# A change to a kernel

A Trainium2 kernel in raw Bass. Each change is traced through the code before it is run; then its result is given, and at the end why.

## The inputs

From the reference program:

~~~python
kernel_name = 'mk_perceiver_d2_seqx_r4_5500a8'
~~~

The reference program's inputs, by name, type and shape:

~~~text
x: float32 [8, 64, 256]
ctx_768: float32 [8, 1601, 192]
L0_xattn_Wq: float32 [256, 256]
L0_xattn_bq: float32 [256]
L0_xattn_Wk: float32 [192, 256]
L0_xattn_bk: float32 [256]
L0_xattn_Wv: float32 [192, 256]
L0_xattn_bv: float32 [256]
L0_xattn_Wo: float32 [256, 256]
L0_xattn_bo: float32 [256]
L0_xattn_ln_gamma: float32 [256]
L0_xattn_ln_beta: float32 [256]
L0_attn_gamma: float32 [256]
L0_attn_w_q: float32 [256, 1024]
L0_attn_w_kv: float32 [256, 2048]
L0_attn_null_kv: float32 [16, 4, 64]
L0_attn_q_scale: float32 [64]
L0_attn_k_scale: float32 [64]
L0_attn_w_out: float32 [1024, 256]
L0_ffn_ln_w: float32 [256]
L0_ffn_ln_b: float32 [256]
L0_ffn_router_w: float32 [256, 8]
L0_ffn_gate_w: float32 [8, 256, 512]
L0_ffn_up_w: float32 [8, 256, 512]
L0_ffn_down_w: float32 [8, 512, 256]
L0_ffn_sh_gate: float32 [256, 512]
L0_ffn_sh_up: float32 [256, 512]
L0_ffn_sh_down: float32 [512, 256]
L1_xattn_g_x: float32 [256]
L1_xattn_b_x: float32 [256]
L1_xattn_g_c: float32 [192]
L1_xattn_b_c: float32 [192]
L1_xattn_Wq: float32 [256, 1024]
L1_xattn_Wk: float32 [192, 1024]
L1_xattn_Wv: float32 [192, 1024]
L1_xattn_Wo: float32 [1024, 256]
L1_attn_Wq: float32 [256, 1024]
L1_attn_Wk: float32 [256, 1024]
L1_attn_Wv: float32 [256, 1024]
L1_attn_W_pre_th: float32 [16, 16]
L1_attn_W_post_th: float32 [16, 16]
L1_attn_mem_k: float32 [16, 4, 64]
L1_attn_mem_v: float32 [16, 4, 64]
L1_attn_head_scale_params: float32 [1, 16, 1, 1]
L1_attn_Wg: float32 [256, 1024]
L1_attn_bg: float32 [1024]
L1_attn_Wo: float32 [1024, 256]
L1_ffn_gate_w: float32 [8, 256]
L1_ffn_w1: float32 [8, 1024, 256]
L1_ffn_w2: float32 [8, 256, 1024]
~~~

## The kernel

This version passes the check below. Parts that the changes do not touch are left out, as marked.

~~~python
from contextlib import ExitStack
import concourse.bass as bass
from concourse import mybir
F32 = mybir.dt.float32
F16 = mybir.dt.float16
U32 = mybir.dt.uint32
ALU = mybir.AluOpType
ACT = mybir.ActivationFunctionType
AX = mybir.AxisListType
P = 128
B, N, D = 8, 64, 256
TOK = B * N
TT = TOK // P
DC = D // P
M, CD = 1601, 192
KT = -(-M // P)
MP = KT * P
TAIL = M - (KT - 1) * P
CB = CD - P
H = 16
E = 8
# ... lines 22 to 25 left out
        self.sem, self.names, self.said = sem, names.split(), 0
# ... lines 27 to 30 left out
    def at(self, name, turn=0):
        return turn * len(self.names) + self.names.index(name) + 1
class Count:
    def __init__(self, sem, each, primed=0):
        self.sem, self.each, self.primed = sem, each, primed
    def at(self, turn, k):
        return turn * self.each + (k + 1 + self.primed)
def wait_apart(eng, sem, value, spare):
    eng.wait_ge(sem, value)
    eng.sem_inc(spare, 1)
def norm_steps(tag):
    return f"{tag}_stats {tag}_aggr {tag}"
def layer_norm(dve, steps, roots, tag, dst, src, work, beside=None):
    stats, aggr, rstd = work
    for t in range(TT):
        ins = dve.bn_stats(stats[:, t, :], src[:, t, :])
# ... lines 47 to 49 left out
        ins = dve.bn_aggr(aggr[:, t, :], stats[:, t, :])
# ... lines 51 to 55 left out
        ins = dve.tensor_scalar(dst[:, t, :], src[:, t, :], aggr[:, t, 0:1], rstd[:, t:t + 1],
                                ALU.subtract, ALU.mult)
# ... lines 58 to 66 left out
class Core:
    def __init__(self, nc, ctx, dram):
# ... lines 69 to 71 left out
        self.spare = nc.alloc_semaphore(name="spare")
# ... lines 73 to 76 left out
        self.ident16 = sb("ident16", [P, P], F16)
# ... lines 78 to 84 left out
    def sem(self, name):
        self.sems.append(self.nc.alloc_semaphore(name=name))
        return self.sems[-1]
# ... lines 88 to 94 left out
def stage_load(core):
    nc, d = core.nc, core.dram
    loaded, made = core.sem("load_loaded"), core.sem("load_made")
# ... lines 98 to 117 left out
def stage_norm(core, tag, inner, prefetch, pool_beside=None, act_beside=None, dve_beside=None):
    nc, d = core.nc, core.dram
    gamma, beta, keep = inner or (None, None, False)
    with ExitStack() as ctx:
        sb = lambda name, shape, dt=F32: ctx.enter_context(nc.sbuf_tensor(f"{tag}_{name}", shape, dt))
        g, b = sb("gamma", [P, DC]), sb("beta", [P, DC])
        psT = ctx.enter_context(nc.psum_tensor(f"{tag}_psT", [P, DC, TOK], F32))
# ... lines 125 to 183 left out
class NextNorm:
    def __init__(self, core, tag, inner=None):
        self.core = core
# ... lines 187 to 193 left out
        self.turned, self.taken = core.sem(f"{tag}_turned"), core.sem(f"{tag}_taken")
# ... lines 195 to 225 left out
    def take(self, act, t, ps):
        act.wait_ge(self.turned, t + 1)
        to = self.core.yT[:, :, t * P:(t + 1) * P]
        if self.loads and t == 0:
            act.wait_ge(self.loaded, 16 * self.loads)
        for c in range(DC if self.loads else 0):
            scale = self.core.next_gamma[:, c:c + 1]
            if self.beta:
                ins = act.activation(to[:, c, :], ps[:, c * P:(c + 1) * P], ACT.Identity, scale=scale,
                                     bias=self.core.next_beta[:, c:c + 1])
            else:
                ins = act.activation(to[:, c, :], ps[:, c * P:(c + 1) * P], ACT.Copy, scale=scale)
        if not self.loads:
            ins = act.activation(to, ps.rearrange("p (c n) -> p c n", n=P), ACT.Copy)
        ins.then_inc(self.taken, 1)
# ... lines 241 to 246 left out
        self.core, W = core, H * 64
# ... lines 248 to 260 left out
        self.core, self.router, self.weights = core, router, weights
# ... lines 262 to 273 left out
        which = e - self.SHARED if e >= self.SHARED else E
# ... lines 275 to 277 left out
class L1CrossWeights:
    def __init__(self, core):
        self.core, W = core, H * 64
        self.raw = core.region[:, 0:KT * CD].rearrange("p (n k) -> p n k", k=CD)
        at = KT * CD
# ... lines 283 to 285 left out
        self.ct = core.region[:, at:at + KT * 3 * P].bitcast(F16).rearrange("p (s n k) -> p s n k", s=2, n=KT)
        at += KT * 3 * P
        self.c5 = core.region[0:65, at:at + KT * P].bitcast(F16).rearrange("p (s n k) -> p s n k", s=2, n=KT)
        self.SPLIT = 7
        self.loaded = core.kept_sem("l1x_loaded")
        self.raw_loaded = [core.kept_sem(f"l1x_raw_loaded{k}") for k in range(2)]
    def load_context(self, sp, j, part):
        tiles = slice(0, self.SPLIT) if part == 0 else slice(self.SPLIT, KT)
        sp.dma_start(self.raw[:, tiles, :], self.core.dram["c_ctx"][j, :, :].rearrange("(n p) k -> p n k", p=P)[:, tiles, :])\
            .then_inc(self.raw_loaded[part], 16)
# ... lines 296 to 303 left out
        self.core, W = core, H * 64
# ... lines 305 to 311 left out
def stage_l0_cross(core, norm, coming, after):
    nc, d = core.nc, core.dram
    HD = D // H
# ... lines 315 to 317 left out
    VW = 2 * HD
# ... lines 319 to 321 left out
    with ExitStack() as ctx:
        sb = lambda name, shape, dt=F32: ctx.enter_context(nc.sbuf_tensor(f"l0x_{name}", shape, dt))
        sem = lambda name: core.sem(f"l0x_{name}")
# ... lines 325 to 341 left out
        c5 = sb("c5", [P, MP], F16)
# ... lines 343 to 351 left out
        NC = len(CHUNKS)
        of_chunk = lambda k: slice(CHUNKS[k][0] * P, CHUNKS[k][1] * P)
        nth = lambda b, k: b * NC + k + 1
# ... lines 355 to 362 left out
        def load_chunk(sp, b, k):
            cols, src = of_chunk(k), d["c_ctxT"][b, :, :]
# ... lines 365 to 367 left out
        def prefetch(sp):
            sp.dma_start(wq[:, :, :], d["L0_xattn_Wq"].rearrange("(c p) n -> p c n", p=P)).then_inc(loaded, 16)
            sp.dma_start(rows[0:1, 0, :], d["L0_xattn_bq"].partition_broadcast(1)).then_inc(loaded, 16)
            for j, (w, b) in enumerate((("L0_xattn_Wk", "L0_xattn_bk"), ("L0_xattn_Wv", "L0_xattn_bv"))):
                cols = slice(j * D, (j + 1) * D)
# ... lines 373 to 398 left out
        def split_hiA(eng, b, k):
            cols = of_chunk(k)
# ... lines 401 to 403 left out
        with ExitStack() as pctx, nc.Block() as block:
            psP = pctx.enter_context(nc.psum_tensor("l0x_psP", [P, 2, 2 * D], F32))
            psS = pctx.enter_context(nc.psum_tensor("l0x_psS", [P, 2, 2, 512], F32))
            psO = pctx.enter_context(nc.psum_tensor("l0x_psO", [P, 512], F32))
            psN = pctx.enter_context(nc.psum_tensor("l0x_psN", [P, 512], F32))
            psM = psN[:, D:2 * D]
            @block.sync
            def _(sp):
# ... lines 412 to 423 left out
                for k, q in enumerate(quarters):
                    src = d["c_l0x_wo"].rearrange("(k t p) h n -> t h p k n", t=2, p=HD)[k // 2, k % 2]
# ... lines 426 to 438 left out
            def _(pool):
                def split_loA(b, k):
                    cols = of_chunk(k)
# ... lines 442 to 487 left out
            def _(pe):
                def project(g):
# ... lines 490 to 496 left out
                    keys, out = slice(n * P, (n + 1) * P), psP[:, g % 2, :]
# ... lines 498 to 512 left out
                def score(g):
# ... lines 514 to 518 left out
                    for c in range(DC):
                        cols = slice(c * P, (c + 1) * P)
# ... lines 521 to 526 left out
                def weigh(g):
                    b, n = divmod(g, KT)
                    s, keys = g % 2, P if n < KT - 1 else TAIL
# ... lines 530 to 603 left out
            def _(act):
                def split_hiB(b, k):
                    cols = of_chunk(k)
# ... lines 607 to 617 left out
                def exp(g):
                    act.wait_ge(rnorms, g + 1)
                    if g >= 2:
                        act.wait_ge(weighed, g - 1)
                    act.wait_ge(scored, g + 1)
                    act.activation(e32[:, g % 2, :], psS[:, g % 2, :, :].rearrange("p a n -> p (a n)"), ACT.Exp,
                                   scale=rn[:, g % 2:g % 2 + 1]).then_inc(exped, 1)
# ... lines 625 to 644 left out
            def _(dve):
                def split_loB(b, k):
                    cols = of_chunk(k)
# ... lines 648 to 831 left out
def stage_l0_self(core, ready, coming, after):
# ... lines 833 to 840 left out
    with ExitStack() as ctx:
        sb = lambda name, shape, dt=F32: ctx.enter_context(nc.sbuf_tensor(f"l0a_{name}", shape, dt))
        sem = lambda name: core.sem(f"l0a_{name}")
# ... lines 844 to 847 left out
        nv, which = sb("nv", [2 * H, W]), sb("which", [2 * H, NN])
# ... lines 849 to 859 left out
        turned, qT_taken, kT_taken = sem("turned"), sem("qT_taken"), sem("kT_taken")
# ... lines 861 to 872 left out
        with nc.Block() as block:
# ... lines 874 to 994 left out
                pe.wait_ge(setup.sem, setup.at("which"))
# ... lines 996 to 1028 left out
            def _(act):
# ... lines 1030 to 1052 left out
                def exp(i, g):
                    act.wait_ge(soft.sem, soft.at("shifted", 2 * i + g))
                    act.activation(e[:, g, :, :], s[:, g, :, :], ACT.Exp).then_inc(exped, 1)
# ... lines 1056 to 1188 left out
def stage_experts(core, ready, coming, after, tag, chunks, gated, keep_top):
    nc, d = core.nc, core.dram
    FIRST = (2 if gated else 1) * DC * P
    WC = FIRST + D
    UN, SUB, RING = ready.UN, ready.SUB, ready.RING
    SHARED = 1 if gated else 0
    ND = (TOK - 1) * keep_top // P
# ... lines 1196 to 1200 left out
    with ExitStack() as ctx:
        sb = lambda name, shape, dt=F32: ctx.enter_context(nc.sbuf_tensor(f"{tag}_{name}", shape, dt))
        sem = lambda name: core.sem(f"{tag}_{name}")
# ... lines 1204 to 1207 left out
        iota, low, rise, full = sb("iota", [P, E]), sb("low", [P, E]), sb("rise", [P, E]), sb("full", [P, 3])
        before = sb("before", [P, E + 1, E * 3])
        nth = sb("nth", [P, ND, E])
        zeros = sb("zeros", [1, 512], F16)
        logits = sb("logits", [P, TT, E])
        best, index = sb("best", [P, TT, 8]), sb("index", [P, TT, 8], U32)
# ... lines 1214 to 1236 left out
        if gated:
# ... lines 1238 to 1240 left out
            sh, sl = sb("sh", [P, chunks, WC], F16), sb("sl", [P, chunks, WC], F16)
# ... lines 1242 to 1246 left out
        rows_loaded, made, zeroed = sem("rows_loaded"), sem("made"), sem("zeroed")
# ... lines 1248 to 1284 left out
        with ExitStack() as pctx, nc.Block() as block:
# ... lines 1286 to 1331 left out
            def _(pe):
# ... lines 1333 to 1364 left out
                def gather(j):
                    q, cols = j // 2, slice(j % 2 * P, j % 2 * P + P)
# ... lines 1367 to 1571 left out
            def _(dve):
# ... lines 1573 to 1664 left out
                    dve.wait_ge(act_s.sem, act_s.at("exp"))
# ... lines 1666 to 1737 left out
                if gated:
                    for c in range(DC):
                        dve.wait_ge(x_hi, c + 1)
                        dve.tensor_tensor(xl[:, c, :], core.yT[:, c, :], xh[:, c, :], ALU.subtract).then_inc(x_lo, 1)
# ... lines 1742 to 1813 left out
def stage_l1_self(core, ready, coming, after):
# ... lines 1815 to 1823 left out
    with ExitStack() as ctx:
        sb = lambda name, shape, dt=F32: ctx.enter_context(nc.sbuf_tensor(f"l1a_{name}", shape, dt))
        sem = lambda name: core.sem(f"l1a_{name}")
# ... lines 1827 to 1848 left out
        turned, qT_taken, kT_taken = sem("turned"), sem("qT_taken"), sem("kT_taken")
# ... lines 1850 to 1863 left out
        with nc.Block() as block:
            @block.sync
            def _(sp):
# ... lines 1867 to 1874 left out
                for slot in range(4):
                    sp.dma_start(v[N:J, slot, :], d["c_mem_v"][0:NM, :, :].rearrange("m h k -> m (h k)")).then_inc(mv_loaded, 16)
# ... lines 1877 to 1899 left out
            def _(pe):
# ... lines 1901 to 1925 left out
                def turn(i, a):
# ... lines 1927 to 1929 left out
                    elif i >= 2:
                        pe.wait_ge(added, i - 1)
                        if i >= 3:
                            pe.wait_ge(after.taken, i - 2)
# ... lines 1934 to 1936 left out
                    ins.then_inc(turned, 1)
# ... lines 1938 to 1990 left out
                def turn_next(t):
                    if t >= 1:
                        pe.wait_ge(after.taken, t)
# ... lines 1994 to 2040 left out
            def _(act):
                def take_qk(i, a):
# ... lines 2043 to 2045 left out
                    act.activation(qk[:, a, :, :].rearrange("p h k -> p (h k)"), ps, ACT.Copy).then_inc(qk_taken, 1)
                def take_v(i):
# ... lines 2048 to 2050 left out
                    act.activation(v_rows[:, :], psA[:, 0:2, :].rearrange("p a n -> p (a n)"), ACT.Copy).then_inc(v_taken, 1)
# ... lines 2052 to 2055 left out
                def take_qT(i):
                    act.wait_ge(turned, 2 * i + 1)
                    act.activation(qT[:, :, :], psA_blocks[:, 0:PR, :], ACT.Copy).then_inc(qT_taken, 1)
                def take_kT(i):
                    act.wait_ge(turned, 2 * i + 2)
                    act.activation(kT[:, :, :, 0:N], psA_blocks[:, PR:2 * PR, :].rearrange("p r (b q) -> p r b q", q=N), ACT.Copy)\
                       .then_inc(kT_taken, 1)
                def take_scores(i, k):
                    act.wait_ge(scored, 2 * i + k + 1)
                    act.activation(sT[:, k, :, 0:PR].rearrange("j q h -> j h q"),
                                   psB[0:J, 2 * k, :].rearrange("j (h q) -> j h q", q=N), ACT.Copy).then_inc(s_even, 1)
                def take_rows(i, k):
                    act.wait_ge(in_rows, 2 * i + k + 1)
                    act.activation(by_two(r, k), rows_of(k), ACT.Copy).then_inc(r_taken, 1)
                def exp(i, k):
                    n = 2 * i + k
                    act.wait_ge(soft.sem, soft.at("shifted", n))
                    act.activation(e[:, k, :, :], s[:, k, :, :], ACT.Exp, scale=-1.0).then_inc(exped, 1)
                def take_back(i, k):
                    act.wait_ge(mixed_back, 2 * i + k + 1)
                    act.activation(aT[:, k, :, 0:N // 2].rearrange("j h q -> j q h"),
                                   psB[0:J, 2 * k, :].rearrange("j (q h) -> j q h", h=H), ACT.Copy).then_inc(a_first, 1)
# ... lines 2078 to 2238 left out
class Bank:
    def __init__(self, ps, filled, taken, names, banks=1):
        self.ps, self.filled, self.taken, self.names, self.banks = ps, filled, taken, names, banks
    def bank(self, name):
        return self.ps[:, self.names.index(name) % self.banks, :]
    def full(self, name, turn=0):
# ... lines 2245 to 2251 stand in the diff
def stage_l1_cross(core, ready, coming, after):
    nc, d = core.nc, core.dram
    DH = 64
    W = H * DH
    PR = H // 2
    HN = H * N
    G = HN // P
    VW = CD + 1
    SCALE = float(DH) ** -0.5
    halves = [slice(0, N), slice(N, P)]
    def tiles(k):
# ... lines 2263 to 2270 stand in the diff
        aA, aB = sb("aA", [P, B, G, P]), sb("aB", [P, B, G, CB])
        gcol, bcol, gscale = sb("gcol", [P, 2]), sb("bcol", [P, 2]), sb("gscale", [P, 2])
        lctx = ctx.enter_context(ExitStack())
        lsb = lambda name, shape, dt=F32: sb(name, shape, dt, lctx)
        qAh, qAl = lsb("qAh", [P, B, HN], F16), lsb("qAl", [P, B, HN], F16)
        qSB = lsb("qSB", [P, B, HN], F16)
        q5 = lsb("q5", [DH + 1, B, HN], F16)
        w_loaded = sem("w_loaded")
        raw, SPLIT, raw_loaded, load_context = ready.raw, ready.SPLIT, ready.raw_loaded, ready.load_context
        stats, aggr, rstd = lsb("stats", [P, KT, 6]), lsb("aggr", [P, KT, 2]), lsb("rstd", [P, KT])
        statted, aggred = Count(sem("statted"), KT), Count(sem("aggred"), KT)
        eps_added, rooted = Count(sem("eps_added"), KT), Count(sem("rooted"), KT)
        zeroed = Count(sem("zeroed"), KT)
        def stage0(dve, m, j):
            dve.wait_ge(raw_loaded[m >= SPLIT], j * 16 + 16)
            dve.bn_stats(stats[:, m, :], raw[:, m, :]).then_inc(statted.sem, 1)
            wait_apart(dve, statted.sem, statted.at(j, m), core.spare)
            dve.bn_aggr(aggr[:, m, :], stats[:, m, :]).then_inc(aggred.sem, 1)
        def stage1(dve, m, j):
            dve.wait_ge(rooted.sem, rooted.at(j, m))
            dve.tensor_scalar(raw[:, m, :], raw[:, m, :], aggr[:, m, 0:1], rstd[:, m:m + 1],
                              ALU.subtract, ALU.mult).then_inc(zeroed.sem, 1)
        def root(pool, m, j):
            wait_apart(pool, aggred.sem, aggred.at(j, m), core.spare)
            pool.tensor_scalar(rstd[:, m:m + 1], aggr[:, m, 1:2], EPS, None, ALU.add).then_inc(eps_added.sem, 1)
            pool.wait_ge(eps_added.sem, eps_added.at(j, m))
            pool.tensor_tensor(rstd[:, m:m + 1], rstd[:, m:m + 1], core.minus_half[:, 0:1], ALU.pow)\
# ... lines 2298 to 2304 stand in the diff
        e32 = core.y[:, :, :].rearrange("p a n -> p (a n)").rearrange("p (c n) -> p c n", c=2)
        eh, el = lsb("eh", [P, 2, HN], F16), lsb("el", [P, 2, HN], F16)
        rden = lsb("rden", [P, G])
        c_hi, c_lo = Count(sem("c_hi"), KT), Count(sem("c_lo"), KT)
        topped, shifted = Count(sem("topped"), 1), Count(sem("shifted"), 1)
        scored = Count(sem("scored"), 2 * KT)
        exped, e_split = Count(sem("exped"), 2 * KT, 2), Count(sem("e_split"), 2 * KT, 2)
        weighed = Count(sem("weighed"), KT, 2)
        rdenned, out_taken = Count(sem("rdenned"), 1), Count(sem("out_taken"), 1, 1)
        made = sem("made")
        qT = aA[:, 0:B // 2, :, :].rearrange("p b g w -> p (b g w)").rearrange("p (r n) -> p r n", n=TOK)
        with ExitStack() as pctx, nc.Block() as block:
            bank = lambda what, n: pctx.enter_context(nc.psum_tensor(f"l1x_{what}_first", [P, n, 512], F32))
            psF = bank("psF", 4)
            bT = Bank(bank("psT", 2), sem("T_filled_first"), sem("T_taken_first"), [f"t{m}" for m in range(KT)] + ["sh1"], 2)
            bM = Bank(bank("psM", 2), sem("M_filled_first"), sem("M_taken_first"),
                      [f"m{m}.{c}" for c in range(2) for m in range(KT)] + ["sh0"], 2)
# ... lines 2322 to 2326 left out
            nth = lambda pr, odd, ab: 4 * pr + 2 * odd + ab + 1
            @block.sync
            def _(sp):
                for columns, name in ((gcol, "L1_xattn_g_c"), (bcol, "L1_xattn_b_c")):
                    values = d[name].rearrange("(k o) -> k o", o=1)
                    sp.dma_start(columns[:, 0:1], values[0:P, :]).then_inc(w_loaded, 16)
                    for half in halves:
                        sp.dma_start(columns[half, 1:2], values[P:CD, :]).then_inc(w_loaded, 16)
                sp.wait_ge(c_lo.sem, c_lo.at(0, SPLIT - 1))
                load_context(sp, 1, 0)
                sp.wait_ge(c_lo.sem, c_lo.at(0, KT - 1))
                load_context(sp, 1, 1)
            @block.gpsimd
            def _(pool):
                for first, end in ((0, SPLIT), (SPLIT, KT)):
# ... lines 2342 to 2347 left out
            @block.tensor
            def _(pe):
                def turn_tile(m):
# ... lines 2351 to 2359 stand in the diff
                    pe.wait_ge(q_hi, nth(4 * c + 3, 1, 1))
                    pe.wait_ge(bT.taken, bT.left(f"t{m}"))
                    pe.wait_ge(bM.taken, bM.free(f"m{m}.{c}"))
                    for g in range(4):
                        cols = slice((4 * c + g) * P, (4 * c + g + 1) * P)
                        for i, (q, x) in enumerate(((qAh, 0), (qSB, 2))):
                            ins = pe.matmul(ps[:, g * P:g * P + keys], q[:, 0, cols], ct[:, 0, m, x * P:x * P + keys],
                                            start=(i == 0), stop=(i == 1))
                    ins.then_inc(bM.filled, 1)
# ... lines 2369 to 2377 left out
                pe.wait_ge(made, 1)
                for pr in range(PR):
                    for odd, ab in folds(pr):
                        if pr:
                            pe.wait_ge(q_lo, nth(pr - 1, odd, ab))
                        pe.matmul(psF[:, 2 * odd + ab, :], ready.wkT[halves[odd], pr, ab * P:(ab + 1) * P], qT[halves[odd], pr, :],
                                  start=True, stop=True).then_inc(folded, 1)
                    for m in turned_beside(pr):
                        turn_tile(m)
# ... lines 2387 to 2391 left out
                for c, bank in enumerate((bM, bT)):
                    ps = bank.bank(f"sh{c}")
                    pe.wait_ge(bank.taken, bank.free(f"sh{c}"))
                    for g in range(4):
                        ins = pe.matmul(ps[0:DH + 1, g * P:(g + 1) * P], shift[:, 4 * c + g, :], core.ident16[:, :],
                                        start=True, stop=True)
                    ins.then_inc(bank.filled, 1)
            @block.scalar
# ... lines 2400 to 2406 stand in the diff
                    act.activation(ct[:, 0, m, :], ps[:, 0:3 * P], ACT.Copy)
                    act.activation(c5[0:CB, 0, m, :], ps[0:CB, 2 * P:3 * P], ACT.Copy).then_inc(bT.taken, 1)
                for pr in range(PR):
                    act.wait_ge(q_done, pr + 1)
                    act.activation(qT[:, pr, :], psF[:, pr % 4, :], ACT.Copy).then_inc(q_taken, 1)
# ... lines 2412 to 2414 left out
                for pr in range(PR):
                    for odd, ab in folds(pr):
                        h = 2 * pr + odd
                        act.wait_ge(folded, nth(pr, odd, ab))
                        act.activation((qAh, qSB)[ab][:, :, h * N:(h + 1) * N],
                                       psF[:, 2 * odd + ab, :].rearrange("p (b q) -> p b q", q=N),
                                       ACT.Copy, scale=gscale[:, ab:ab + 1]).then_inc(q_hi, 1)
# ... lines 2422 to 2425 left out
                for c, bank in enumerate((bM, bT)):
                    ps = bank.bank(f"sh{c}")
                    act.wait_ge(bank.filled, bank.full(f"sh{c}"))
                    act.activation(q5[DH:DH + 1, 0, c * 512:(c + 1) * 512], ps[DH:DH + 1, :], ACT.Copy).then_inc(bank.taken, 1)
            @block.vector
# ... lines 2431 to 2438 stand in the diff
                    dve.tensor_reduce(tops[:, 4 * c:4 * c + 4, m],
                                      bM.bank(job).rearrange("p (g k) -> p g k", k=P)[:, :, 0:keys], AX.X, ALU.max)\
                       .then_inc(bM.taken, 1)
                dve.sem_inc(bT.taken, 1)
                dve.sem_inc(bM.taken, 1)
                for m in range(KT):
# ... lines 2445 to 2451 stand in the diff
                    stage1(dve, m, 0)
                dve.wait_ge(gscaled, 1)
                for m in range(8):
                    context_lo(m)
                for pr in range(PR):
                    for odd, ab in folds(pr):
                        h, rows = 2 * pr + odd, slice(0, CB if ab else P)
                        dve.wait_ge(q_hi, nth(pr, odd, ab))
                        dve.scalar_tensor_tensor(
                            (qAl, q5)[ab][rows, :, h * N:(h + 1) * N], psF[rows, 2 * odd + ab, :].rearrange("p (b q) -> p b q", q=N),
                            gscale[rows, ab:ab + 1], (qAh, qSB)[ab][rows, :, h * N:(h + 1) * N], ALU.mult, ALU.subtract)\
# ... lines 2463 to 2469 left out
                dve.wait_ge(bM.taken, bM.left(bM.names[-2]))
                dve.tensor_reduce(top[:, :], tops[:, :, :], AX.X, ALU.max).then_inc(topped.sem, 1)
                dve.wait_ge(topped.sem, topped.at(0, 0))
                dve.tensor_scalar(shift[:, :, DH], top[:, :], -1.0, None, ALU.mult).then_inc(shifted.sem, 1)
        with ExitStack() as pctx, nc.Block() as block:
# ... lines 2475 to 2492 stand in the diff
                    for n in range(KT if more else 0):
                        for m in tiles(n):
                            root(pool, m, j)
                turns(pool, body)
# ... lines 2497 to 2537 stand in the diff
                        ins = pe.matmul(psS[0:keys, c * 512:(c + 1) * 512], x[0:rows, s, n, k:k + keys],
                                        q[0:rows, bass.ds(b, 1), c * 512:(c + 1) * 512].rearrange("p a n -> p (a n)"),
                                        start=(i == 0), stop=(i == len(passes) - 1))
                    ins.then_inc(scored.sem, 1)
                def weigh(n, c, b, s):
                    keys, e = (P if n < KT - 1 else TAIL), (s + n) % 2
                    pe.wait_ge(e_split.sem, e_split.at(b, 2 * n + c))
                    if n == 0 and c == 0:
                        pe.wait_ge(out_taken.sem, out_taken.at(b, -1))
# ... lines 2547 to 2573 stand in the diff
                    weigh(KT - 1, 1, b, s)
                turns(pe, body)
            @block.scalar
            def _(act):
                def exp(n, c, b, s):
                    u, keys, e = 2 * n + c, (P if n < KT - 1 else TAIL), (s + n) % 2
                    act.wait_ge(weighed.sem, weighed.at(b, n - 2))
                    act.wait_ge(e_split.sem, e_split.at(b, u - 2))
                    act.wait_ge(scored.sem, scored.at(b, u))
# ... lines 2583 to 2618 stand in the diff
                    keys = P if m < KT - 1 else TAIL
                    dve.wait_ge(bM.filled, bM.full(job, turn))
                    dve.tensor_reduce(tops[:, 4 * c:4 * c + 4, m],
                                      bM.bank(job)[:, :].rearrange("p (g k) -> p g k", k=P)[:, :, 0:keys],
                                      AX.X, ALU.max).then_inc(bM.taken, 1)
                def lo_half(n, c, b, s):
                    u, keys, e = 2 * n + c, (P if n < KT - 1 else TAIL), (s + n) % 2
                    dve.wait_ge(exped.sem, exped.at(b, u))
                    dve.tensor_tensor(el[0:keys, e, c * 512:(c + 1) * 512], e32[0:keys, c, :],
                                      eh[0:keys, e, c * 512:(c + 1) * 512], ALU.subtract).then_inc(e_split.sem, 1)
                def body(b, j, slot, turn, more):
                    s = 1 - slot
                    coming_tiles = lambda k: tiles(k) if more else []
                    for n in range(KT):
                        ms = m_jobs(n) if more else []
                        for job in ms[0:2]:
                            take(job, turn)
# ... lines 2636 to 2639 left out
                            stage1(dve, m, j)
                        for job in ms[2:]:
                            take(job, turn)
                        lo_half(n, 1, b, s)
# ... lines 2644 to 2650 stand in the diff
                    dve.wait_ge(weighed.sem, weighed.at(b, KT - 1))
                    sums = psO[:, :].rearrange("p (k n) -> p k n", n=512)[:, :, 0:2 * VW]\
                        .rearrange("p k (g w) -> p k g w", w=VW)
                    dve.reciprocal(rden[:, :].rearrange("p (k g) -> p k g", g=2), sums[:, :, :, 0])\
                       .then_inc(rdenned.sem, 1)
                    dve.wait_ge(rdenned.sem, rdenned.at(b, 0))
                    for part, cols in ((aA, slice(1, 1 + P)), (aB, slice(1 + P, VW))):
                        width = cols.stop - cols.start
                        ins = dve.tensor_tensor(
                            part[:, bass.ds(b, 1), :, :].rearrange("p a (k g) w -> p (a k) g w", g=2),
                            sums[:, :, :, cols],
                            rden[:, :].rearrange("p (k g) -> p k g", g=2)[:, :, :, None]
                            .to_broadcast([P, 4, 2, width]), ALU.mult)
                    ins.then_inc(out_taken.sem, 1)
                dve.sem_inc(exped.sem, exped.primed)
# ... lines 2666 to 2672 stand in the diff
        wo, wvA, wvB = sb("wo", [P, PR, D]), sb("wvA", [P, W]), sb("wvB", [P, W])
        aTA, aTB = sb("aTA", [P, 2, 2, B, N]), sb("aTB", [P, 2, 2, B, N])
        outT = sb("outT", [P, PR, TOK])
        wv_loaded, wo_loaded = sem("wv_loaded"), sem("wo_loaded")
        JOBS = [(kind, g) for p in range(G // 2) for kind, g in (("A", 2 * p), ("B", 2 * p), ("A", 2 * p + 1))]
        turned, takenS, takenV = sem("end_turned"), sem("end_taken_scalar"), sem("end_taken_vector")
        valued, valuesS, valuesV = sem("end_valued"), sem("end_values_scalar"), sem("end_values_vector")
        projected, added = sem("end_projected"), sem("end_added")
        job = lambda kind, g: JOBS.index((kind, g))
        with ExitStack() as pctx, nc.Block() as block:
            bank = lambda what, n=1: pctx.enter_context(nc.psum_tensor(f"l1x_{what}_end", [P, n, 512], F32))
            psR, psV, psX = bank("psR", 4), bank("psV", 2), bank("psX", 2)
            proj = psX[:, :, :].rearrange("p a (t n) -> p (a t) n", n=D)
            @block.sync
            def _(sp):
                sp.dma_start(wvA[:, :], d["L1_xattn_Wv"][0:P, :]).then_inc(wv_loaded, 16)
                for half in halves:
                    sp.dma_start(wvB[half, :], d["L1_xattn_Wv"][P:CD, :]).then_inc(wv_loaded, 16)
# ... lines 2691 to 2696 left out
            def job_taken(eng, k):
                eng.wait_ge(takenV if k % 2 else takenS, k // 2 + 1)
            @block.tensor
            def _(pe):
                def turn_job(k):
                    kind, g = JOBS[k]
                    if k >= 2:
                        job_taken(pe, k - 2)
                    for b in range(B):
                        part = aA[:, b, g, :] if kind == "A" else aB[:, b, g:g + 2, :].rearrange("p g w -> p (g w)")
                        ins = pe.transpose(psR[:, k % 2 * 2 + b // 4, b % 4 * P:(b % 4 + 1) * P], part, core.ident[:, :])
                    ins.then_inc(turned, 1)
# ... lines 2709 to 2747 left out
            def take_job(eng, k):
                kind, g = JOBS[k]
                eng.wait_ge(turned, k + 1)
                dst, c = (aTA[:, g % 2], 0) if kind == "A" else (aTB[:, g // 2 % 2], 1)
                if g >= (2 if kind == "A" else 4):
                    eng.wait_ge(valued, g - 1 if kind == "A" else g - 2)
                return dst, psR[:, k % 2 * 2:k % 2 * 2 + 2, :].rearrange("p c (b h q) -> p h (c b) q", h=2, q=N), c
            @block.scalar
            def _(act):
                def take(k):
                    dst, src, c = take_job(act, k)
                    for hh in range(2):
                        ins = act.activation(dst[:, hh, :, :], src[:, hh, :, :], ACT.Identity,
                                             scale=gcol[:, c:c + 1], bias=bcol[:, c:c + 1])
                    ins.then_inc(takenS, 1)
                def take_values(g):
                    act.wait_ge(valued, g + 1)
                    act.activation(outT[:, g, :], psV[:, g % 2, :], ACT.Copy).then_inc(valuesS, 1)
# ... lines 2766 to 2776 left out
            def _(dve):
                def take(k):
                    dst, src, c = take_job(dve, k)
                    for hh in range(2):
                        ins = dve.tensor_scalar(dst[:, hh, :, :], src[:, hh, :, :], gcol[:, c:c + 1], bcol[:, c:c + 1],
                                                ALU.mult, ALU.add)
                    ins.then_inc(takenV, 1)
# ... lines 2784 to 2818 left out
        core = Core(nc, ctx, dram)
# ... lines 2820 to 2830 left out
def _constants():
# ... lines 2832 to 2837 left out
    rows, cols = np.arange(N)[:, None], np.arange(N + 2)[None, :]
# ... lines 2839 to 2908 left out
~~~

## The check

Each version is built for the chip and then run in the instruction-level simulator with its race detector on. The run must end, and the outputs must be finite and agree with the reference within bounds. A version can fail by a data race, a semaphore race, a deadlock, NaN or inf, wrong values, a read of memory that it has not written, or a refusal by the build. The simulator fills memory that was never written with NaN and refuses most reads of bytes that still belong to an earlier tile. The race detector takes semaphore waits and drains, with what follows from them, as order. Queue order serves between TensorE's matmuls and transposes, except in the row-tile case below; on another engine it does not order a compute instruction's write after an earlier compute instruction's read, whatever the distance. It also counts as data races, when nothing orders them, two engines on one PSUM bank and 32-partition quadrant, reads included; two matmuls from different row tiles of one tiling mode into one bank and quadrant; and two Pool instructions in which different Q7 cores both read or both write the same 16 partitions, the cores being counted from each operand's start partition. A wait on an engine's compute instruction covers its earlier compute instructions. Most reads of SBUF or PSUM bytes last written under another tensor's name are refused, padding included.

## Change 1, to the kernel above

~~~diff
--- before.py
+++ after.py
@@ -2245,7 +2245,7 @@
         return turn * len(self.names) + (self.names.index(name) + 1)
     def free(self, name, turn=0):
         if self.banks > 1:
-            return max(self.names.index(name) + 2 - self.banks, 1)
+            return max(turn * len(self.names) + self.names.index(name) + 2 - self.banks, 1)
         return turn * len(self.names) + (self.names.index(name) + 1)
     def left(self, name, turn=0, ago=0):
         return turn * len(self.names) + (self.names.index(name) + 2 - ago * len(self.names))
@@ -2263,8 +2263,10 @@
         return [m for m in range(KT) if m * 10 // KT == k]
     t_jobs = lambda n: [f"t{m}" for m in tiles(n - 2)]
     m_jobs = lambda n: [f"m{m}.{c}" for m in tiles(n - 3) for c in range(2)]
-    t_names = [j for n in range(KT) for j in t_jobs(n)] + ["sh1"]
-    m_names = [j for n in range(KT) for j in m_jobs(n)] + ["sh0"]
+    m_names = [j for n in range(KT) for j in m_jobs(n)] + ["sh0", "sh1"]
+    ONE = 15
+    HI = ONE + 1
+    LO = ONE + VW
     with ExitStack() as ctx:
         sb = lambda name, shape, dt=F32, to=ctx: to.enter_context(nc.sbuf_tensor(f"l1x_{name}", shape, dt))
         sem = lambda name: core.sem(f"l1x_{name}")
@@ -2298,7 +2300,7 @@
                 .then_inc(rooted.sem, 1)
         q_done, q_taken, folded, q_hi, q_lo = sem("q_done"), sem("q_taken"), sem("folded"), sem("q_hi"), sem("q_lo")
         gscaled = sem("gscaled")
-        ch, cl = lsb("ch", [P, 2, KT, VW + CB], F16), lsb("cl", [P, 2, KT, CD], F16)
+        ch, cl = lsb("ch", [P, 2, KT, LO + CB], F16), lsb("cl", [P, 2, KT, CD], F16)
         ct, c5 = ready.ct, ready.c5
         tops, top = lsb("tops", [P, G, KT]), lsb("top", [P, G])
         shift = lsb("shift", [P, G, DH + 1], F16)
@@ -2351,9 +2353,9 @@
                     ps = bT.bank(f"t{m}")
                     pe.wait_ge(c_lo.sem, c_lo.at(0, m))
                     pe.wait_ge(bT.taken, bT.free(f"t{m}"))
-                    pe.matmul(ps[:, 0:P], ch[:, 0, m, 1:1 + P], core.ident16[:, :], start=True, stop=True)
+                    pe.matmul(ps[:, 0:P], ch[:, 0, m, HI:HI + P], core.ident16[:, :], start=True, stop=True)
                     pe.matmul(ps[:, P:2 * P], cl[:, 0, m, 0:P], core.ident16[:, :], start=True, stop=True)
-                    pe.matmul(ps[:, 2 * P:3 * P], ch[:, 0, m, 1 + P:1 + P + 2 * CB], core.ident16[:, :], start=True, stop=True)\
+                    pe.matmul(ps[:, 2 * P:3 * P], ch[:, 0, m, HI + P:HI + P + 2 * CB], core.ident16[:, :], start=True, stop=True)\
                         .then_inc(bT.filled, 1)
                 def maxima(m, c):
                     ps, keys = bM.bank(f"m{m}.{c}"), P if m < KT - 1 else TAIL
@@ -2400,7 +2402,7 @@
             def _(act):
                 def context_hi(m):
                     act.wait_ge(zeroed.sem, zeroed.at(0, m))
-                    act.activation(ch[:, 0, m, 1:VW], raw[:, m, :], ACT.Copy).then_inc(c_hi.sem, 1)
+                    act.activation(ch[:, 0, m, HI:LO], raw[:, m, :], ACT.Copy).then_inc(c_hi.sem, 1)
                 def take_turned(m):
                     ps = bT.bank(f"t{m}")
                     act.wait_ge(bT.filled, bT.full(f"t{m}"))
@@ -2431,8 +2433,8 @@
             def _(dve):
                 def context_lo(m):
                     dve.wait_ge(c_hi.sem, c_hi.at(0, m))
-                    dve.tensor_tensor(ch[:, 0, m, VW:VW + CB], raw[:, m, P:CD], ch[:, 0, m, 1 + P:VW], ALU.subtract)
-                    dve.tensor_tensor(cl[:, 0, m, :], raw[:, m, :], ch[:, 0, m, 1:VW], ALU.subtract).then_inc(c_lo.sem, 1)
+                    dve.tensor_tensor(ch[:, 0, m, LO:LO + CB], raw[:, m, P:CD], ch[:, 0, m, HI + P:LO], ALU.subtract)
+                    dve.tensor_tensor(cl[:, 0, m, :], raw[:, m, :], ch[:, 0, m, HI:LO], ALU.subtract).then_inc(c_lo.sem, 1)
                 def take_maxima(m, c):
                     job, keys = f"m{m}.{c}", P if m < KT - 1 else TAIL
                     dve.wait_ge(bM.filled, bM.full(job))
@@ -2445,7 +2447,7 @@
                     stage0(dve, m, 0)
                 dve.memset(shift[:, :, :], 0.0)
                 dve.memset(c5[DH:DH + 1, :, :, :], 1.0)
-                dve.memset(ch[:, :, :, 0:1], 1.0).then_inc(made, 1)
+                dve.memset(ch[:, :, :, ONE:HI], 1.0).then_inc(made, 1)
                 dve.wait_ge(w_loaded, 96)
                 dve.tensor_scalar(gscale[:, :], gcol[:, :], SCALE, None, ALU.mult).then_inc(gscaled, 1)
                 for m in range(KT):
@@ -2475,18 +2477,31 @@
             bank = lambda what, n=1: pctx.enter_context(nc.psum_tensor(f"l1x_{what}_loop", [P, n * 512], F32))
             psS, psO = bank("psS", 2), bank("psO", 4)
             one_bank = lambda ps: ps[:, :].rearrange("p (k n) -> p k n", n=512)
-            bT = Bank(one_bank(bank("psT")), sem("T_filled_loop"), sem("T_taken_loop"), t_names)
-            bM = Bank(one_bank(bank("psM")), sem("M_filled_loop"), sem("M_taken_loop"), m_names)
+            bM = Bank(one_bank(bank("psM", 2)), sem("M_filled_loop"), sem("M_taken_loop"), m_names, 2)
+            turned = [sem(f"turned{k}") for k in range(2)]
+            TURNS = 16 * 3
+            def turned_tile(eng, n):
+                if n >= 0:
+                    eng.wait_ge(turned[n % 2], TURNS * (n // 2 + 1))
+            copied = Count(sem("copied"), KT)
             def turns(eng, body):
                 for b in range(B):
                     body(b, b + 1, (b + 1) % 2, b, b + 1 < B)
             @block.sync
             def _(sp):
-                for b in range(B - 2):
-                    sp.wait_ge(c_lo.sem, c_lo.at(b, KT + SPLIT - 1))
-                    load_context(sp, b + 2, 0)
-                    sp.wait_ge(c_lo.sem, c_lo.at(b, KT + KT - 1))
-                    load_context(sp, b + 2, 1)
+                def turn_tile(j, slot, m):
+                    nth = (j - 1) * KT + m
+                    turned_tile(sp, nth - 2)
+                    sp.wait_ge(c_lo.sem, c_lo.at(j, m))
+                    for to, src in ((ct[:, slot, m, 0:P], ch[:, slot, m, HI:HI + P]),
+                                    (ct[:, slot, m, P:2 * P], cl[:, slot, m, 0:P]),
+                                    (ct[:, slot, m, 2 * P:3 * P], ch[:, slot, m, HI + P:HI + P + 2 * CB])):
+                        sp.dma_start(to, src, transpose=True).then_inc(turned[nth % 2], 16)
+                for b in range(B - 1):
+                    for m in range(KT):
+                        turn_tile(b + 1, (b + 1) % 2, m)
+                        if b + 2 < B and m in (SPLIT - 1, KT - 1):
+                            load_context(sp, b + 2, 0 if m < KT - 1 else 1)
             @block.gpsimd
             def _(pool):
                 def body(b, j, slot, turn, more):
@@ -2497,41 +2512,31 @@
             @block.tensor
             def _(pe):
                 def side(job, b, j, slot, turn):
-                    kind = job[0]
-                    ps = (bT if kind == "t" else bM).bank(job)
-                    if kind == "t":
-                        m = int(job[1:])
-                        pe.wait_ge(c_lo.sem, c_lo.at(j, m))
-                        pe.wait_ge(bT.taken, bT.free(job, turn))
-                        pe.matmul(ps[:, 0:P], ch[:, slot, m, 1:1 + P], core.ident16[:, :], start=True, stop=True)
-                        pe.matmul(ps[:, P:2 * P], cl[:, slot, m, 0:P], core.ident16[:, :], start=True, stop=True)
-                        pe.matmul(ps[:, 2 * P:3 * P], ch[:, slot, m, 1 + P:1 + P + 2 * CB], core.ident16[:, :],
-                                  start=True, stop=True).then_inc(bT.filled, 1)
-                    elif kind == "m":
-                        m, c = [int(v) for v in job[1:].split(".")]
-                        keys = P if m < KT - 1 else TAIL
-                        pe.wait_ge(bT.taken, bT.left(f"t{m}", turn))
-                        pe.wait_ge(bM.taken, bM.free(job, turn))
-                        for g in range(4):
-                            cols = slice((4 * c + g) * P, (4 * c + g + 1) * P)
-                            for i, (q, x) in enumerate(((qAh, 0), (qSB, 2))):
-                                ins = pe.matmul(ps[:, g * P:g * P + keys], q[:, j, cols], ct[:, slot, m, x * P:x * P + keys],
-                                                start=(i == 0), stop=(i == 1))
-                        ins.then_inc(bM.filled, 1)
+                    m, c = [int(v) for v in job[1:].split(".")]
+                    ps, keys = bM.bank(job), P if m < KT - 1 else TAIL
+                    turned_tile(pe, turn * KT + m)
+                    pe.wait_ge(bM.taken, bM.free(job, turn))
+                    for g in range(4):
+                        cols = slice((4 * c + g) * P, (4 * c + g + 1) * P)
+                        for i, (q, x) in enumerate(((qAh, 0), (qSB, 2))):
+                            ins = pe.matmul(ps[:, g * P:g * P + keys], q[:, j, cols], ct[:, slot, m, x * P:x * P + keys],
+                                            start=(i == 0), stop=(i == 1))
+                    ins.then_inc(bM.filled, 1)
                 def spread_shift(j, turn):
                     pe.wait_ge(shifted.sem, shifted.at(j, 0))
-                    for c, bank in enumerate((bM, bT)):
-                        ps = bank.bank(f"sh{c}")
-                        pe.wait_ge(bank.taken, bank.free(f"sh{c}", turn))
+                    for c in range(2):
+                        ps = bM.bank(f"sh{c}")
+                        pe.wait_ge(bM.taken, bM.free(f"sh{c}", turn))
                         for g in range(4):
                             ins = pe.matmul(ps[0:DH + 1, g * P:(g + 1) * P], shift[:, 4 * c + g, :], core.ident16[:, :],
                                             start=True, stop=True)
-                        ins.then_inc(bank.filled, 1)
+                        ins.then_inc(bM.filled, 1)
                 def score(n, c, b, s):
                     u, keys = 2 * n + c, (P if n < KT - 1 else TAIL)
                     if n == 0 and c == 0:
-                        pe.wait_ge(bM.taken, bM.left("sh0", b, 1))
-                        pe.wait_ge(bT.taken, bT.left("sh1", b, 1))
+                        if b:
+                            pe.wait_ge(bM.taken, bM.left("sh1", b, 1))
+                            pe.wait_ge(copied.sem, copied.at(b - 1, KT - 1))
                     pe.wait_ge(exped.sem, exped.at(b, u - 2))
                     passes = ((ct, 0, qAh, P), (ct, P, qAh, P), (ct, 0, qAl, P), (ct, 2 * P, qSB, P), (c5, 0, q5, DH + 1))
                     for i, (x, k, q, rows) in enumerate(passes):
@@ -2547,27 +2552,25 @@
                     for g in range(4 * c, 4 * c + 4):
                         cols, o = slice(g * P, (g + 1) * P), g // 2 * 512 + g % 2 * VW
                         first = n == 0 and g % 2 == 0
-                        pe.matmul(psO[:, o:o + VW], eh[0:keys, e, cols], ch[0:keys, s, n, 0:VW],
+                        pe.matmul(psO[:, o:o + VW], eh[0:keys, e, cols], ch[0:keys, s, n, ONE:LO],
                                   start=first, stop=False, skip_group_check=True)
                         pe.matmul(psO[:, o + 1:o + VW], eh[0:keys, e, cols], cl[0:keys, s, n, :],
                                   start=False, stop=False, skip_group_check=True)
-                        ins = pe.matmul(psO[:, o:o + VW], el[0:keys, e, cols], ch[0:keys, s, n, 0:VW],
+                        ins = pe.matmul(psO[:, o:o + VW], el[0:keys, e, cols], ch[0:keys, s, n, ONE:LO],
                                         start=False, stop=(n == KT - 1), skip_group_check=True)
                     if c == 1:
                         ins.then_inc(weighed.sem, 1)
                 def body(b, j, slot, turn, more):
                     s = 1 - slot
                     for n in range(KT):
-                        ms, ts = (m_jobs(n), t_jobs(n)) if more else ([], [])
+                        ms = m_jobs(n) if more else []
                         work = [(score, n, 0), (score, n, 1)] + ([(weigh, n - 1, 0), (weigh, n - 1, 1)] if n else [])
-                        for k in range(max(len(work), len(ms), len(ts))):
+                        for k in range(max(len(work), len(ms))):
                             if k < len(ms):
                                 side(ms[k], b, j, slot, turn)
                             if k < len(work):
                                 what, tile, c = work[k]
                                 what(tile, c, b, s)
-                            if k < len(ts):
-                                side(ts[k], b, j, slot, turn)
                     weigh(KT - 1, 0, b, s)
                     if more:
                         spread_shift(j, turn)
@@ -2583,36 +2586,32 @@
                     ps = psS[0:keys, c * 512:(c + 1) * 512]
                     act.activation(e32[0:keys, c, :], ps, ACT.Exp)
                     act.activation(eh[0:keys, e, c * 512:(c + 1) * 512], ps, ACT.Exp).then_inc(exped.sem, 1)
-                def take(job, b, j, slot, turn):
-                    act.wait_ge(bT.filled, bT.full(job, turn))
-                    ps, m = bT.bank(job), int(job[1:])
-                    act.activation(ct[:, slot, m, :], ps[:, 0:3 * P], ACT.Copy)
-                    act.activation(c5[0:CB, slot, m, :], ps[0:CB, 2 * P:3 * P], ACT.Copy).then_inc(bT.taken, 1)
                 def body(b, j, slot, turn, more):
                     s = 1 - slot
                     act.wait_ge(weighed.sem, weighed.at(b, -1))
                     for n in range(KT):
-                        ts = t_jobs(n) if more else []
-                        for k in range(max(2, len(ts))):
-                            if k < 2:
-                                exp(n, k, b, s)
-                            if k < len(ts):
-                                take(ts[k], b, j, slot, turn)
+                        for c in range(2):
+                            exp(n, c, b, s)
+                            if c == 0:
+                                for m in (tiles(n - 3) if more else []):
+                                    turned_tile(act, turn * KT + m)
+                                    act.activation(c5[0:CB, slot, m, :], ct[0:CB, slot, m, 2 * P:3 * P], ACT.Copy)\
+                                        .then_inc(copied.sem, 1)
                         for m in tiles(n - 1) if more else []:
                             act.wait_ge(zeroed.sem, zeroed.at(j, m))
-                            act.activation(ch[:, slot, m, 1:VW], raw[:, m, :], ACT.Copy).then_inc(c_hi.sem, 1)
-                    for c, bank in enumerate((bM, bT)) if more else ():
-                        ps = bank.bank(f"sh{c}")
-                        wait_apart(act, bank.filled, bank.full(f"sh{c}", turn), core.spare)
+                            act.activation(ch[:, slot, m, HI:LO], raw[:, m, :], ACT.Copy).then_inc(c_hi.sem, 1)
+                    for c in range(2 if more else 0):
+                        ps = bM.bank(f"sh{c}")
+                        wait_apart(act, bM.filled, bM.full(f"sh{c}", turn), core.spare)
                         act.activation(q5[DH:DH + 1, j, c * 512:(c + 1) * 512], ps[DH:DH + 1, :], ACT.Copy)\
-                            .then_inc(bank.taken, 1)
+                            .then_inc(bM.taken, 1)
                 turns(act, body)
             @block.vector
             def _(dve):
                 def stage2(m, j, slot):
                     dve.wait_ge(c_hi.sem, c_hi.at(j, m))
-                    dve.tensor_tensor(ch[:, slot, m, VW:VW + CB], raw[:, m, P:CD], ch[:, slot, m, 1 + P:VW], ALU.subtract)
-                    dve.tensor_tensor(cl[:, slot, m, :], raw[:, m, :], ch[:, slot, m, 1:VW], ALU.subtract)\
+                    dve.tensor_tensor(ch[:, slot, m, LO:LO + CB], raw[:, m, P:CD], ch[:, slot, m, HI + P:LO], ALU.subtract)
+                    dve.tensor_tensor(cl[:, slot, m, :], raw[:, m, :], ch[:, slot, m, HI:LO], ALU.subtract)\
                         .then_inc(c_lo.sem, 1)
                 def take(job, turn):
                     m, c = [int(v) for v in job[1:].split(".")]
@@ -2644,7 +2643,7 @@
                         for m in coming_tiles(n - 1):
                             stage2(m, j, slot)
                     if more:
-                        dve.wait_ge(bM.taken, bM.left(bM.names[-2], turn))
+                        dve.wait_ge(bM.taken, bM.left("sh0", turn) - 1)
                         dve.tensor_reduce(top[:, :], tops[:, :, :], AX.X, ALU.max).then_inc(topped.sem, 1)
                         dve.wait_ge(topped.sem, topped.at(j, 0))
                         dve.tensor_scalar(shift[:, :, DH], top[:, :], -1.0, None, ALU.mult).then_inc(shifted.sem, 1)
@@ -2666,7 +2665,6 @@
                 dve.sem_inc(e_split.sem, e_split.primed)
                 dve.sem_inc(weighed.sem, weighed.primed)
                 dve.sem_inc(out_taken.sem, out_taken.primed)
-                dve.sem_inc(bT.taken, 1)
                 dve.sem_inc(bM.taken, 1)
                 turns(dve, body)
         lctx.close()
~~~

### Trace

1. The diff in order.
- `Bank.free` for several banks now adds `turn * len(names)`.
- `t_names` goes. `m_names` gains `sh1`. New `ONE=15`, `HI=16`, `LO=15+193=208`.
- `ch` rows widen from 257 to 272 fp16, and every `ch` slice shifts, in the first block and the loop.
- The loop's `bT` goes and `bM` takes two banks. Semaphores `turned0`, `turned1` and `copied` are new.
- SP issues three DMA transposes per tile into `ct`, and context loads move into that loop.
- PE loses its turning jobs and has new waits in `side`, `spread_shift` and `score`.
- ACT copies `c5` from `ct`, not from PSUM. Both shift rows go through `bM`.
- DVE gets new `stage2` columns and a new wait before `top`. The `bT.taken` priming goes.

2. `free` in the first block. Its calls pass no turn, so `max(0 + index + 2 - 2, 1)` is the old value. Nothing changes there.

3. Columns of `ch`. ACT writes 16..207 (192 values). DVE writes the low half of the last 64 at 208..271, from `raw[P:CD]` minus `HI + P:LO` = 144..207, 64 wide. The memset writes column 15 of both slots. `weigh` reads `ONE:LO` = 15..207, which is 193 = VW, the ones first. The third transpose reads 144..271, 128 wide. Columns 0..14 are never written; does anything read them? Every printed slice starts at 15 or later, so no. Growth is 15*2*13*2 = 780 bytes; the total cannot be formed.

4. Legality of the transposes. SP is an HWDGE issuer, the dtype is fp16, and each block is 128 partitions by 128 columns, SBUF to SBUF. The Trainium skill's DMA page asks for 2-byte data, a partition count in multiples of 16, 32-byte alignment and HWDGE. A `ch` row is 544 bytes = 17*32; HI is byte 32 and HI+P is byte 288, both multiples of 32. A `cl` row is 384 bytes and a `ct` row 768, with blocks at 256 and 512. Offsets inside the tensors fit. The bases depend on the allocator and on left-out lines, so only the offsets are established. All printed transposes are on the one SP stream, which avoids the two-stream corruption.

5. Values. The old matmul against the identity gave `ct[x, key] = ch[key, x]` with exact fp16; the transpose gives the same. `c5[0:64]` takes `ct[0:64, 2P:3P]`, the high half of the last 64 columns, as `ps[0:CB, 2P:3P]` did. The layout agrees.

6. `turned` counts. Tile number is `(j-1)*13 + m` on SP and `turn*KT + m` on PE and ACT; j-1 equals turn. Tiles 0 and 1 issue freely. Tile 2 waits for `turned[0] >= 48`, all three DMAs of tile 0. Tile 13 (turn 1, m=0) waits for tile 11: 48*6 on semaphore 1. Tile 90 waits for tile 88: 48*45 on semaphore 0. Can increments of a later tile fill an earlier wait? The later tile of that parity is issued only after the full count, so no value is ambiguous.

7. Overwriting `ct[slot]` in turn b. PE read that slot as `s` in the scores of turn b-1. SP waits `c_lo.at(j,m)`; DVE's `stage2` waits `c_hi`; ACT issued `c_hi` after `weighed.at(b,-1)` = 13b+2, which is the priming plus 13b weighs. The last weigh follows all the scores on PE, so they are covered. The same ACT wait protects `c5[slot]` and `ch[slot]`. ACT's own read of `ct` for `c5`, two turns back, precedes the later `c_hi` and is covered by it.

8. DMA reads of `ch` and `cl` against their next writers. PE waits for `turned` in the maxima of every m, all 13 per turn, before the weighs that gate ACT's next rewrite of that slot. DVE's rewrite of `cl` waits on `c_hi` behind that. Ordered.

9. Removed PE waits. PE waited directly on `c_lo` before; do the weighs of the next batch still follow `cl`? PE waits `turned`, whose DMA was issued after SP's `c_lo` wait, so the order carries. For `c5`, `score` at n=0 waits `copied.at(b-1,12)` = 13b. For b=0 slot 0 comes from the first block.

10. `raw` reloads. After tile 6 SP has waited `c_lo.at(j,6)`, the old `at(b, KT+6)` with j=b+1; after tile 12, `at(j,12)`. The loads run for b=0..5, contexts 2..7. The reads by `stage2` and ACT come before that increment.

11. `bM` counts. Names number 26+2 = 28, even, so bank parity holds over turns. With priming 1, job K needs K-2 taken, value K, and `free` gives K (job 0 gives 1). In turn 1, job 28 waits 28 and job 29 waits 29: could a DVE take of job 28 stand in for ACT's missing `sh1`? `score` at n=0 first waits `left("sh1", b, 1)` = 28b+1, all 28b jobs taken, and side jobs start only at n=3. That closes it. `sh1` is job 27 and waits 27; could ACT's take of `sh0` stand in for job 25? `spread_shift` waits `shifted`, which DVE raises after all 26 takes. DVE's wait is `left("sh0",t)-1` = 28t+27, the priming plus 28t+26 jobs, correct.

12. PSUM. 2+4+2 = 8 banks. DVE or ACT reads bank K%2 while PE may write the other; PE returns to it only at K+2. ACT reads `sh0` in bank 0 while PE fills `sh1` in bank 1. `q5` row 64 is read after PE's `sh1` wait, and ACT takes `sh0` first.

13. Cycles. `tiles` puts m=0,1 at 0 and m=12 at 9. DVE finishes `stage2` for tiles 0 and 1 at n=1; PE and ACT want them at n=3. Tile 12 is split at n=10, wanted at n=12. SP waits only for `c_lo` and its own older DMAs. In n=3 PE fills `m1.0` after `score(3,1)`, needing `m0.0` taken, which DVE takes first. ACT's `exp(3,0)` comes before its `turned` wait, and `exp(3,1)` needs nothing from the side jobs. At the last turn `more` is false on every engine and SP stops at b=6. No cycle appears.

14. Names. `turned` is rebound in the end phase, but `turned_tile` is called only within the loop block. The inner `nth` in `turn_tile` is local. No printed loop line still uses the old `bT`.

15. Weighing. The riskiest new access is the DMA write into `ct[slot]` over bytes the previous turn's scores read; `act.wait_ge(weighed.sem, weighed.at(b, -1))` through `c_hi` and `c_lo` closes it. What remains is base alignment or a builder rule on the transpose, where no printed line shows a fault. The forecast is a pass.

Verdict before the run: it passes the check (chance of passing: 82 in 100).

### Result

The version passed the check. It also gave the right result on a Trainium2 chip.

## Why change 1 passed

A near version failed with a semaphore race:

~~~text
SemaphoreRace: PE (I-14333) waits for semaphore $144 l1x_turned >= 48, which can be met by SP (I-13409) (incremented it to 16), SP (I-13410) (incremented it to 32), SP (I-13411) (incremented it to 48) and also by SP (I-13410) (incremented it to 32), SP (I-13411) (incremented it to 48), SP (I-13413) (incremented it to 64): on hardware the wait may pass after either.
~~~

From that version to this one:

~~~diff
--- before.py
+++ after.py
@@ -2479,6 +2479,9 @@
             one_bank = lambda ps: ps[:, :].rearrange("p (k n) -> p k n", n=512)
             bM = Bank(one_bank(bank("psM", 2)), sem("M_filled_loop"), sem("M_taken_loop"), m_names, 2)
-            turned = Count(sem("turned"), KT)
+            turned = [sem(f"turned{k}") for k in range(2)]
             TURNS = 16 * 3
+            def turned_tile(eng, n):
+                if n >= 0:
+                    eng.wait_ge(turned[n % 2], TURNS * (n // 2 + 1))
             copied = Count(sem("copied"), KT)
             def turns(eng, body):
@@ -2488,9 +2491,11 @@
             def _(sp):
                 def turn_tile(j, slot, m):
+                    nth = (j - 1) * KT + m
+                    turned_tile(sp, nth - 2)
                     sp.wait_ge(c_lo.sem, c_lo.at(j, m))
                     for to, src in ((ct[:, slot, m, 0:P], ch[:, slot, m, HI:HI + P]),
                                     (ct[:, slot, m, P:2 * P], cl[:, slot, m, 0:P]),
                                     (ct[:, slot, m, 2 * P:3 * P], ch[:, slot, m, HI + P:HI + P + 2 * CB])):
-                        sp.dma_start(to, src, transpose=True).then_inc(turned.sem, 16)
+                        sp.dma_start(to, src, transpose=True).then_inc(turned[nth % 2], 16)
                 for b in range(B - 1):
                     for m in range(KT):
@@ -2510,5 +2515,5 @@
                     m, c = [int(v) for v in job[1:].split(".")]
                     ps, keys = bM.bank(job), P if m < KT - 1 else TAIL
-                    pe.wait_ge(turned.sem, TURNS * (turn * KT + m + 1))
+                    turned_tile(pe, turn * KT + m)
                     pe.wait_ge(bM.taken, bM.free(job, turn))
                     for g in range(4):
@@ -2590,5 +2595,5 @@
                             if c == 0:
                                 for m in (tiles(n - 3) if more else []):
-                                    act.wait_ge(turned.sem, TURNS * (turn * KT + m + 1))
+                                    turned_tile(act, turn * KT + m)
                                     act.activation(c5[0:CB, slot, m, :], ct[0:CB, slot, m, 2 * P:3 * P], ACT.Copy)\
                                         .then_inc(copied.sem, 1)
~~~

The easiest place to break was the completion count of the transposes. Each tile takes three DMAs of 16, so `TURNS` is 48. This version alternates `turned[nth % 2]`, and SP runs `turned_tile(sp, nth - 2)` before issuing tile `nth`. When PE waits for 48 on `turned[0]`, only tile 0's three DMAs can have raised it to 48, because tile 2 is issued after that full count.

The near version had one `turned.sem` and no such SP wait. PE's wait for `l1x_turned >= 48` could be met by I-13409, I-13410 and I-13411, or by I-13410, I-13411 and I-13413, the last likely tile 1's first transpose. PE could then read part of tile 0's `ct` before it landed.

The message states the race. The Trainium skill's DMA page gives the chip rule: DMAs complete in no fixed order, and with two in flight on one semaphore the later one's increments can fill the earlier wait. Three sharing one semaphore are safe here because the wait asks for their whole sum. The near version on a chip: not run.

The trace in hindsight. The forecast was right. Step 6 decided it: it checks that a later tile of the same parity is issued only after the full count, which is what the near version lacked. Its values recount: 48, 48*6 for tile 11, 48*45 for tile 88.

Step 13 is false in "`exp(3,1)` needs nothing from the side jobs". It waits for `score(3,1)`, which PE issues behind `m0.0` and `m0.1`, both waiting for tile 0's transposes. No cycle follows, since tile 0 is split by `stage2` at n=1 and SP needs no score of n=3.

The alignment of the `ct` base in step 4 rested on left-out lines, and the space total in step 3 could not be formed; the build and the chip run settle both.

To carry over. When several DMAs per item signal completion and the next item's may be in flight, check that each increment a wait does not count is ordered after the wait or after the increments that it counts; alternating two semaphores needs the same of item n against item n-2, and here the issuer first waits for item n-2.
